# A change to a kernel

A Trainium2 kernel in raw Bass. Each change is traced through the code before it is run; then its result is given, and at the end why.

## The inputs

The reference program's inputs, by name, type and shape:

~~~text
x: float32 [32, 64, 256]
ctx_2048: float32 [32, 64, 256]
mask_BxS2_bf1: bool [32, 64]
L0_xattn_ln1_w: float32 [256]
L0_xattn_ln1_b: float32 [256]
L0_xattn_q_w: float32 [256, 256]
L0_xattn_q_b: float32 [256]
L0_xattn_k_w: float32 [256, 256]
L0_xattn_k_b: float32 [256]
L0_xattn_v_w: float32 [256, 256]
L0_xattn_v_b: float32 [256]
L0_xattn_cproj_w: float32 [256, 256]
L0_xattn_cproj_b: float32 [256]
L0_xattn_ln2_w: float32 [256]
L0_xattn_ln2_b: float32 [256]
L0_xattn_fc_w: float32 [256, 1024]
L0_xattn_fc_b: float32 [1024]
L0_xattn_proj_w: float32 [1024, 256]
L0_xattn_proj_b: float32 [256]
~~~

## The kernel

This version passes the check below. Parts that the changes do not touch are left out, as marked.

~~~python
from contextlib import ExitStack
import numpy as np
import concourse.bass as bass
from concourse import mybir
F32 = mybir.dt.float32
F32R = mybir.dt.float32r
BF16 = mybir.dt.bfloat16
U8 = mybir.dt.uint8
ALU = mybir.AluOpType
ACT = mybir.ActivationFunctionType
AX = mybir.AxisListType
P = 128
B, S, D, H = 32, 64, 256, 16
HD = D // H
INNER = 4 * D
N = B * S
KC = D // P
MB = INNER // P
GT = 256
TT = GT // P
G = N // GT
BG = GT // S
HP = H // 2
EPS = 1e-5
SCALE = 1.0 / float(np.sqrt(np.float32(HD)))
MASKED = -(2.0 ** 100)
PARTS = 3
N_PARTS = 2
Q_SLOTS = (0, 0, 0, 1, 1, 2)
K_SLOTS = (0, 1, 2, 0, 1, 0)
MASK_ROW = HD * len(Q_SLOTS)
SCORE_ROWS = MASK_ROW + 1
SHIFT_ROWS = SCORE_ROWS + N_PARTS
# ... lines 34 to 36 left out
PAIR_OF_ONES = float(np.array([0x3F803F80], np.uint32).view(np.float32)[0])
COLS = {"ln1_w": 0, "ln1_b": 2, "q_b": 4, "k_b": 6, "v_b": 8, "ln2_w": 10, "ln2_b": 12, "fc_b": 14}
N_COLS = 14 + MB
def head_pos(h):
    return (h % 8) * 2 + h // 8
class Group:
    def __init__(self, j, c):
        self.j, self.c = j, c
        self.slot = c % 2
    def count(self, per_group, k=0):
        const = per_group * self.c + k
        if isinstance(self.j, int):
            return 2 * per_group * self.j + const
        return self.j * (2 * per_group) + const
    def loads(self, per_load, before=0):
        const = per_load * (self.c // 2 + 1 - before)
        if isinstance(self.j, int):
            return per_load * self.j + const
        return self.j * per_load + const
    def start(self):
        return self.count(GT)
def wait(eng, sem, value):
    if isinstance(value, int) and value <= 0:
        return
    eng.wait_ge(sem, value)
def build(nc, x, ctx_t, mask, cols, cproj_b, proj_b, q_w, k_w, v_w, cproj_w, fc_w, proj_w, out):
    x_v = x.rearrange("(g t p) d -> g p t d", p=P, t=TT)
    ctx_v = ctx_t.rearrange("(k p) n -> p k n", p=P)
    x_rows = x.rearrange("(t p) d -> p t d", p=P)
    out_rows = out.rearrange("(t p) d -> p t d", p=P)
    with ExitStack() as stack:
        def sb(name, shape, dt=F32):
            return stack.enter_context(nc.sbuf_tensor(name, shape, dt))
        def psum(name, shape, dt=F32):
            return stack.enter_context(nc.psum_tensor(name, shape, dt))
        def sem(name):
            return stack.enter_context(nc.semaphore(name))
        names = ("q", "k", "v", "c")
        w_raw = {n: sb(f"w_raw_{n}", [P, KC, D]) for n in names}
        w_hi = {n: sb(f"w_hi_{n}", [P, KC, D], F32R) for n in names}
        w_lo = {n: sb(f"w_lo_{n}", [P, KC, D], F32R) for n in names}
        fc_raw = sb("fc_raw", [P, KC, INNER])
        fc_hi = sb("fc_hi", [P, KC, INNER], F32R)
        fc_lo = sb("fc_lo", [P, KC, INNER], F32R)
        proj_raw = sb("proj_raw", [P, MB, D])
        proj_hi = sb("proj_hi", [P, MB, D], F32R)
        proj_lo = sb("proj_lo", [P, MB, D], F32R)
        col = sb("col", [P, N_COLS])
        q_bias = sb("q_bias", [P, KC])
        fc_bias = sb("fc_bias", [P, MB])
        vb_rep = sb("vb_rep", [P, KC, P])
        c_bias = sb("c_bias", [P, D])
        cb_rows = sb("cb_rows", [P, D])
        pb_rows = sb("pb_rows", [P, D])
        ident = sb("ident", [P, P])
        ident_b = sb("ident_b", [P, P], BF16)
        ones_bd = sb("ones_bd", [P, 2, HD])
# ... lines 94 to 101 stand in the diff
        ctx_lo = sb("ctx_lo", [P, KC, GT], F32R)
        st1 = sb("st1", [P, TT, 6])
        mv1 = sb("mv1", [P, TT, 2])
        ve1 = sb("ve1", [P, TT])
        rs1 = sb("rs1", [P, TT])
# ... lines 107 to 113 stand in the diff
        v_bd = [sb(f"v_bd{s}", [P, BG, HP, 2, HD]) for s in range(2)]
        xb = [sb(f"xb{s}", [P, TT, D]) for s in range(2)]
        mx = [sb(f"mx{p}", [P, H]) for p in range(TT)]
        n_parts = [sb(f"n_parts{p}", [P, N_PARTS, H], BF16) for p in range(TT)]
# ... lines 118 to 130 left out
        z2_hi = sb("z2_hi", [P, KC, GT], F32R)
        z2_lo = sb("z2_lo", [P, KC, GT], F32R)
# ... lines 133 to 136 left out
        bank0 = psum("bank0", [P, 2, 256])
# ... lines 138 to 140 left out
        bank5 = psum("bank5", [P, 2, 256])
        bank6 = psum("bank6", [P, 2, 256])
        bank7 = psum("bank7", [P, 2, KC, P])
        n_t_ps = bank4[0:N_PARTS * H, 0, 0:P]
        w_loaded = {n: sem(f"w_loaded_{n}") for n in ("q", "k", "v", "c", "fc", "proj")}
        col_loaded = sem("col_loaded")
        rows_loaded = sem("rows_loaded")
        mask_loaded = sem("mask_loaded")
        x_loaded = [sem(f"x_loaded{s}") for s in range(2)]
        ctx_loaded = [sem(f"ctx_loaded{s}") for s in range(2)]
        q_stacked = [sem(f"q_stacked{s}") for s in range(2)]
        k_stacked = [sem(f"k_stacked{s}") for s in range(2)]
        n_stacked = [sem(f"n_stacked{p}") for p in range(TT)]
# ... lines 154 to 167 stand in the diff
        v_made = sem("v_made")
        z_turned = sem("z_turned")
# ... lines 170 to 178 left out
        ctx_high = sem("ctx_high")
# ... lines 180 to 202 left out
        k_left = sem("k_left")
        q_left = sem("q_left")
# ... lines 205 to 211 left out
        ctx_split = sem("ctx_split")
        rs1_made = sem("rs1_made")
        rs2_made = sem("rs2_made")
        xb_made = sem("xb_made")
        hb_made = sem("hb_made")
        k_third = sem("k_third")
# ... lines 218 to 226 stand in the diff
            return isinstance(g.j, int) and g.count(1) >= G - 2
        def is_last(g):
            return late(g) and g.count(1) == G - 1
# ... lines 230 to 244 left out
        def _(sp):
            def stack_part(g, k, name, slots, stacks, stacked, made):
                sp.wait_ge(made[k], g.count(1, 1))
                for n in range(len(slots)):
# ... lines 249 to 259 stand in the diff
                    stack_part(g, k, "k", K_SLOTS, k_stack, k_stacked, (k_lead, k_second, k_third))
            def stack_q(g, parts=range(PARTS)):
# ... lines 262 to 279 stand in the diff
            def full_step(a, b, c, ahead=True):
                if ahead:
                    load_x(Group(a.j, a.c + 1))
                    load_ctx(Group(a.j, a.c + 1))
                sp.wait_ge(shifted, a.count(4, -4))
# ... lines 285 to 291 left out
            def load_x(g):
                wait(sp, z_made, g.count(1, -1))
                wait(sp, xb_made, g.count(1, -1))
                sp.dma_start(x_in[g.slot][:], x_rows[:, bass.ds(g.count(TT), TT), :]).then_inc(x_loaded[g.slot], 16)
            def load_ctx(g):
                wait(sp, ctx_split, g.count(1, -1))
                sp.dma_start(ctx_in[g.slot][:],
                             ctx_v[:, :, bass.ds(g.start(), GT)]).then_inc(ctx_loaded[g.slot], 16)
            def load_w(name, dst, w):
# ... lines 301 to 320 stand in the diff
                full_step(Group(0, i + 1), Group(0, i), Group(0, i - 1))
            full_step(Group(0, G - 1), Group(0, G - 2), Group(0, G - 3), ahead=False)
            store(Group(0, G - 2))
            last = Group(0, G - 1)
            for t in range(TT):
                sp.wait_ge(y_made, last.count(1, 1 + t))
                sp.dma_start(out_rows[:, last.count(TT, t), :], y[last.slot][:, t, :]).then_inc(stored[last.slot], 16)
            sp.wait_ge(stored[0], 16 * (G // 2))
            sp.wait_ge(stored[1], 16 * (G // 2 - 1 + TT))
        @block.gpsimd
        def _(pool):
            gp = nc.gpsimd
# ... lines 333 to 345 stand in the diff
            def scale_1(a):
                pool.wait_ge(var1_made, a.count(1, 1))
                wait(pool, z_made, a.count(1))
                gp.tensor_tensor(rs1[:], ve1[:], power[:], ALU.pow).then_inc(rs1_made, 1)
            def x_and_bias(a):
                pool.wait_ge(x_loaded[a.slot], a.loads(16))
# ... lines 352 to 384 stand in the diff
                row_scale(b, 1)
            def full_step(a, b, c, ahead=True):
                third_k(a)
                third_q(a)
# ... lines 389 to 406 left out
            def last_mlp(c):
                keep_hidden(c, 0)
# ... lines 409 to 418 stand in the diff
            def keep_hidden(g, p):
# ... lines 420 to 425 stand in the diff
                wait(pool, projected, g.count(2, p))
                gp.tensor_tensor(o_lo[:], o[:], o_hi[:].bitcast(F32), ALU.subtract).then_inc(o_split, 1)
            run_steps(pool, first_step, second_step, full_step, last_attention, last_mlp)
        @block.scalar
        def _(act):
            sc = nc.scalar
            def fetch_table(func):
# ... lines 433 to 447 stand in the diff
                sc.copy(n_t[p][:], n_t_ps).then_inc(n_kept, 1)
            def stack_maxima(g, p):
                act.wait_ge(n_kept, g.count(2, p + 1))
                act.dma_start(q_stack[g.slot][SCORE_ROWS:SHIFT_ROWS, :, P * p:P * p + P], n_t[p][:]) \
                   .then_inc(n_stacked[p], 16)
            def exp(g, p):
                wait(act, weighed, g.count(2, p - 1))
                for s in range(2):
                    act.wait_ge(shifted, g.count(4, 2 * p + s + 1))
                    sc.activation(probs[p][:, 4 * s:4 * s + 4, :, :],
                                  scores[:, s, :].rearrange("p (h b q) -> p h b q", h=4, b=2),
                                  ACT.Exp, scale=SCALE).then_inc(exped, 1)
            def o_lead(g, p):
                act.wait_ge(o_made, g.count(2, p + 1))
                wait(act, projected, g.count(2, p))
                sc.copy(o_hi[:], o[:]).then_inc(o_high, 1)
            def chunk(g, m):
                act.wait_ge(fc_made, g.count(4, m + 1))
                for h in range(2):
                    last = sc.activation(gelu[:, 2 * m + h, :], fc_bank(g, m)[:, h, :], ACT.Gelu_apprx_tanh,
                                         bias=fc_bias[:, 2 * m + h:2 * m + h + 1])
                last.then_inc(gelued, 1)
            def high(dst, src, count):
# ... lines 471 to 480 stand in the diff
                act.wait_ge(v_made, a.count(1, 1))
                if zeroed:
                    act.wait_ge(v_zeroed, 2)
                wait(act, weighed, a.count(2, -2))
# ... lines 485 to 492 left out
            def high_of_z(a):
                act.wait_ge(z_turned, a.count(1, 1))
                wait(act, q_made, a.count(1))
                high(z_hi, bank1, z_high)
            def lead_k(a):
                lead(a, "k", k_made, bank0, col[:, COLS["k_b"]:COLS["k_b"] + KC], k_stacked, 16 * LOADS_K, k_lead)
            def lead_q(a):
                lead(a, "q", q_made, bank1, q_bias, q_stacked, 16 * LOADS_Q, q_lead)
            def second_k(a):
# ... lines 502 to 562 stand in the diff
                second_q(a)
                exp(b, 1)
                fetch_table(ACT.Gelu_apprx_tanh)
                if first_full(c):
                    act.wait_ge(bias_ready, 3)
# ... lines 568 to 597 left out
                    chunk(c, m)
            run_steps(act, first_step, second_step, full_step, last_attention, last_mlp)
# ... lines 600 to 609 stand in the diff
                dve.wait_ge(scored, g.count(2, p + 1))
                ve.reduce_max(mx[p][:], scores[:, :, :].rearrange("p s (h k) -> p (s h) k", k=S),
                              AX.X).then_inc(maxed, 1)
                dve.wait_ge(maxed, g.count(2, p + 1))
                wait(dve, n_turned, g.count(2, p - 1))
                lead, rest = [n_parts[p][:, k, :].rearrange("p (i w) -> p w i", w=2) for k in range(N_PARTS)]
                m = mx[p][:].rearrange("p (w i) -> p w i", w=2)
                ve.tensor_scalar(lead, m, -1.0, None, ALU.mult).then_inc(n_lead, 1)
                dve.wait_ge(n_lead, g.count(2, p + 1))
                ve.scalar_tensor_tensor(rest, m, -1.0, lead, ALU.mult, ALU.subtract).then_inc(n_split, 1)
            def hidden(g, p):
                bank = (bank1, bank5)[p]
# ... lines 622 to 626 left out
                ve.bn_stats(st2[:, p, :], hid[:, p, :]).then_inc(st2_made, 1)
            def variance2(g, p):
                dve.wait_ge(st2_made, g.count(2, p + 1))
                carry_wait()
                ve.bn_aggr(mv2[:, p, :], st2[:, p, :]).then_inc(mv2_made, 1)
                dve.wait_ge(mv2_made, g.count(2, p + 1))
                ve.tensor_scalar(ve2[:, p:p + 1], mv2[:, p, 1:2], EPS, None, ALU.add).then_inc(var2_made, 1)
            def normal2(g, p):
                dve.wait_ge(rs2_made, g.count(2, p + 1))
                wait(dve, z2_turned, g.count(1))
                ve.tensor_scalar(z2[:, p, :], hid[:, p, :], mv2[:, p, 0:1], rs2[:, p:p + 1],
                                 ALU.subtract, ALU.mult).then_inc(z2_made, 1)
            def left(g, n, lead, bank, bias, second, rest_made):
                dve.wait_ge(lead, g.count(1, 1))
# ... lines 641 to 647 stand in the diff
                ve.reciprocal(recip[:], bank7[:, 1, :, :]).then_inc(recip_made, 1)
                dve.wait_ge(recip_made, g.count(2, p + 1))
                wait(dve, o_split, g.count(2, p))
                ve.tensor_tensor(o[:], bank7[:, 0, :, :], recip[:], ALU.mult).then_inc(o_made, 1)
            def output(c):
                dve.wait_ge(mlp_made, c.count(1, 1))
                dve.wait_ge(hb_made, c.count(2, 2))
                wait(dve, stored[c.slot], c.loads(16, before=1))
                bank = bank4 if late(c) else bank6
                ve.tensor_tensor(y[c.slot][:], bank[:], hb[c.slot][:], ALU.add).then_inc(y_made, 1)
            def parts_of(g, m):
                dve.wait_ge(gelued, g.count(4, m + 1))
                wait(dve, mlp_made, g.count(1))
                ve.tensor_copy(g_hi[:, 2 * m:2 * m + 2, :], gelu[:, 2 * m:2 * m + 2, :]).then_inc(g_high, 1)
# ... lines 662 to 664 left out
            def stats1(a):
                dve.wait_ge(x_loaded[a.slot], a.loads(16))
                for t in range(TT):
                    last = ve.bn_stats(st1[:, t, :], x_in[a.slot][:, t, :])
                last.then_inc(st1_made, 1)
            def variance1(a):
                dve.wait_ge(st1_made, a.count(1, 1))
                carry_wait()
                for t in range(TT):
                    last = ve.bn_aggr(mv1[:, t, :], st1[:, t, :])
                last.then_inc(mv1_made, 1)
                dve.wait_ge(mv1_made, a.count(1, 1))
                ve.tensor_scalar(ve1[:], mv1[:, :, 1], EPS, None, ALU.add).then_inc(var1_made, 1)
            def normal1(a):
                dve.wait_ge(rs1_made, a.count(1, 1))
                wait(dve, z_turned, a.count(1))
                for t in range(TT):
                    last = ve.tensor_scalar(z[:, t, :], x_in[a.slot][:, t, :], mv1[:, t, 0:1], rs1[:, t:t + 1],
                                            ALU.subtract, ALU.mult)
                last.then_inc(z_made, 1)
            def left_k(a):
                left(a, "k", k_lead, bank0, col[:, COLS["k_b"]:COLS["k_b"] + KC], k_third, k_left)
            def left_q(a):
                left(a, "q", q_lead, bank1, q_bias, q_third, q_left)
            def rest_of_z(a):
                dve.wait_ge(z_high, a.count(1, 1))
# ... lines 691 to 775 stand in the diff
                outputs(b, 0)
# ... lines 777 to 821 left out
        def _(pe):
            mm = nc.tensor.matmul
            def three_pass(out_ap, a_hi, a_lo, b_hi, b_lo, first, last):
                mm(out_ap, a_hi, b_hi, start=first, stop=False, skip_group_check=True)
                mm(out_ap, a_lo, b_hi, start=False, stop=False, skip_group_check=True)
                return mm(out_ap, a_hi, b_lo, start=False, stop=last, skip_group_check=True)
            def by_feature(bank, name, r_hi, r_lo):
                for m in range(KC):
                    cols_m = slice(P * m, P * m + P)
                    for k in range(KC):
                        last = three_pass(bank[:, m, :], w_hi[name][:, k, cols_m], w_lo[name][:, k, cols_m],
                                          r_hi[:, k, :], r_lo[:, k, :], m == 0 and k == 0, k == KC - 1)
                return last
# ... lines 835 to 853 left out
            def turn_maxima(g, p):
                pe.wait_ge(n_split, g.count(2, p + 1))
                if p:
                    pe.wait_ge(n_kept, g.count(2, 1))
                mm(n_t_ps, n_parts[p][:].rearrange("p k h -> p (k h)"), ident_b[:], start=True, stop=True,
                   skip_group_check=True).then_inc(n_turned, 1)
            def shift(g, p):
# ... lines 861 to 866 left out
                for s in range(2):
                    for i in range(4):
                        for b in range(2):
                            rows = slice(S * (2 * p + b), S * (2 * p + b) + S)
                            for par in range(2):
                                pos = head_pos(2 * (4 * s + i) + par)
                                last = mm(scores[S * par:S * par + S, s, P * i + S * b:P * i + S * b + S],
                                          k[0:SHIFT_ROWS, pos, rows], q[0:SHIFT_ROWS, pos, rows],
                                          start=True, stop=True,
                                          skip_group_check=True)
                    last.then_inc(shifted, 1)
            def weigh(g, p):
# ... lines 879 to 891 left out
            def project(g, p, g_next):
                pe.wait_ge(o_split, g.count(2, p + 1))
                if p == 0:
                    if g_next is not None:
                        pe.wait_ge(q_left, g_next.count(1, 1))
                    bank = bank1
                else:
                    bank = bank5
# ... lines 900 to 903 left out
            def fc_chunk(g, m):
                bank = fc_bank(g, m)
                for h in range(2):
                    cols_m = slice(P * (2 * m + h), P * (2 * m + h) + P)
                    for k in range(KC):
                        last = three_pass(bank[:, h, :], fc_hi[:, k, cols_m], fc_lo[:, k, cols_m],
                                          z2_hi[:, k, :], z2_lo[:, k, :], h == 0 and k == 0, k == KC - 1)
                last.then_inc(fc_made, 1)
# ... lines 912 to 931 stand in the diff
                pe.wait_ge(z2_made, c.count(2, 2))
                turn(bank0, z2).then_inc(z2_turned, 1)
            def make_q(a):
                pe.wait_ge(z_split, a.count(1, 1))
                by_feature(bank1, "q", z_hi, z_lo).then_inc(q_made, 1)
            def column_sums(out_cols, w_name_raw, vec, blocks):
                for m in blocks:
                    for k in range(KC):
                        last = mm(out_cols[:, m:m + 1], w_name_raw[:, k, P * m:P * m + P],
                                  col[:, COLS[vec] + k:COLS[vec] + k + 1],
# ... lines 942 to 965 stand in the diff
                score(g, 0)
            def mlp(g, m, t):
                rows = slice(P * t, P * t + P)
# ... lines 969 to 978 left out
                return last
# ... lines 980 to 1017 stand in the diff
                turn_maxima(b, 1)
                make_q(a)
                shift(b, 0)
                make_v(a, 0)
                pe.wait_ge(k_left, a.count(1, 1))
                turn_z2(c)
# ... lines 1024 to 1029 stand in the diff
                fc_chunk(c, 1)
                pe.wait_ge(gelued, c.count(4, 1))
                fc_chunk(c, 2)
                weigh(b, 1)
                pe.wait_ge(gelued, c.count(4, 2))
# ... lines 1035 to 1040 stand in the diff
                pe.wait_ge(gelued, c.count(4, 4))
                project(b, 1, a)
                turn_maxima(a, 0)
# ... lines 1044 to 1111 left out
~~~

## The check

Each version is built for the chip and then run in the instruction-level simulator with its race detector on. The run must end, and the outputs must be finite and agree with the reference within bounds. A version can fail by a data race, a semaphore race, a deadlock, NaN or inf, wrong values, a read of memory that it has not written, or a refusal by the build. The simulator fills memory that was never written with NaN and refuses most reads of bytes that still belong to an earlier tile. The race detector takes semaphore waits and drains, with what follows from them, as order. Queue order serves between TensorE's matmuls and transposes, except in the row-tile case below; on another engine it does not order a compute instruction's write after an earlier compute instruction's read, whatever the distance. It also counts as data races, when nothing orders them, two engines on one PSUM bank and 32-partition quadrant, reads included; two matmuls from different row tiles of one tiling mode into one bank and quadrant; and two Pool instructions in which different Q7 cores both read or both write the same 16 partitions, the cores being counted from each operand's start partition. A wait on an engine's compute instruction covers its earlier compute instructions. Most reads of SBUF or PSUM bytes last written under another tensor's name are refused, padding included.

## Change 1, to the kernel above

~~~diff
--- before.py
+++ after.py
@@ -94,8 +94,9 @@
         wait_carrier = sb("wait_carrier", [1, 1])
         table_scratch = sb("table_scratch", [1, 1])
         power = sb("power", [P, TT])
-        mask_u8 = sb("mask_u8", [1, N], U8)
-        mask_row = sb("mask_row", [1, N], BF16)
+        mask_u8 = sb("mask_u8", [G, GT], U8)
+        mask_rows = sb("mask_rows", [G, GT], BF16)
+        one_rows = sb("one_rows", [SHIFT_ROWS - MASK_ROW, GT], BF16)
         x_in = [sb(f"x_in{s}", [P, TT, D]) for s in range(2)]
         ctx_in = [sb(f"ctx_in{s}", [P, KC, GT]) for s in range(2)]
         ctx_hi = sb("ctx_hi", [P, KC, GT], F32R)
@@ -107,7 +108,8 @@
         z = sb("z", [P, TT, D])
         z_hi = sb("z_hi", [P, KC, GT], F32R)
         z_lo = sb("z_lo", [P, KC, GT], F32R)
-        part = {(n, k): sb(f"part_{n}{k}", [P, KC, GT], BF16) for n in "qk" for k in range(PARTS)}
+        part = {(n, k): [sb(f"part_{n}{k}{s}", [P, KC, GT], BF16) for s in range(2)]
+                for n in "qk" for k in range(PARTS)}
         rest = {n: sb(f"rest_{n}", [P, KC, GT]) for n in "qk"}
         q_stack = [sb(f"q_stack{s}", [P, H, GT], BF16) for s in range(2)]
         k_stack = [sb(f"k_stack{s}", [P, H, GT], BF16) for s in range(2)]
@@ -154,14 +156,15 @@
         stored = [sem(f"stored{s}") for s in range(2)]
         idents_zeroed = sem("idents_zeroed")
         idents_ready = sem("idents_ready")
+        one_rows_set = sem("one_rows_set")
         ones_zeroed = sem("ones_zeroed")
         ones_ready = sem("ones_ready")
         stacks_set = [sem(f"stacks_set{s}") for s in range(2)]
         v_zeroed = sem("v_zeroed")
         mask_ready = sem("mask_ready")
         vb_repeated = sem("vb_repeated")
-        w_high = sem("w_high")
-        w_split = sem("w_split")
+        w_high = {n: sem(f"w_high_{n}") for n in ("q", "k", "v", "c", "fc", "proj")}
+        w_split = {n: sem(f"w_split_{n}") for n in ("q", "k", "v", "c", "fc", "proj")}
         bias_summed = sem("bias_summed")
         bias_ready = sem("bias_ready")
         k_made = sem("k_made")
@@ -218,9 +221,8 @@
         q_third = sem("q_third")
         o_split = sem("o_split")
         block = stack.enter_context(nc.Block())
-        def set_stack(eng, s, stacks):
-            eng.memset(stacks[s][MASK_ROW:SHIFT_ROWS, :, :].rearrange("p h t -> p (h t)").bitcast(F32), PAIR_OF_ONES) \
-               .then_inc(stacks_set[s], 1)
+        def ctx_parts(a):
+            return (z2_hi, z2_lo) if a.c == 1 else (ctx_hi, ctx_lo)
         def first_full(c):
             return c.c == 0
         def late(g):
@@ -249,11 +251,11 @@
                     if slots[n] == k:
                         sp.dma_start(stacks[g.slot][HD * n:HD * (n + 1), :, :]
                                      .rearrange("r (h m) t -> r h (m t)", m=KC),
-                                     part[name, k][:].rearrange("p m t -> p (m t)")) \
+                                     part[name, k][g.slot][:].rearrange("p m t -> p (m t)")) \
                           .then_inc(stacked[g.slot], 16)
             def stack_mask(g):
                 sp.dma_start(k_stack[g.slot][MASK_ROW:MASK_ROW + 1, :, :],
-                             mask_row[0:1, bass.ds(g.start(), GT)].unsqueeze(1).broadcast_to([1, H, GT])) \
+                             mask_rows[g.c:g.c + 1, :].unsqueeze(1).broadcast_to([1, H, GT])) \
                   .then_inc(k_stacked[g.slot], 16)
             def stack_k(g, parts=range(PARTS)):
                 for k in parts:
@@ -262,18 +264,29 @@
                 for k in parts:
                     stack_part(g, k, "q", Q_SLOTS, q_stack, q_stacked, (q_lead, q_second, q_third))
             def first_step(a):
-                stack_k(a)
-                sp.wait_ge(stacks_set[0], 1)
+                stack_k(a, (0,))
+                stack_q(a, (0,))
+                for k in (1, 2):
+                    stack_k(a, (k,))
+                    stack_q(a, (k,))
+                sp.wait_ge(stacks_set[0], 16)
                 sp.wait_ge(mask_ready, 1)
-                stack_mask(a)
-                stack_q(a)
-            def second_step(a, b):
-                stack_k(a)
-                sp.wait_ge(stacks_set[1], 1)
                 stack_mask(a)
                 load_x(Group(0, 2))
                 load_ctx(Group(0, 2))
-                stack_q(a)
+                load_w("c", w_raw["c"], cproj_w)
+                load_row(cb_rows, cproj_b)
+                load_w("fc", fc_raw, fc_w)
+            def second_step(a, b):
+                sp.wait_ge(stacks_set[1], 16)
+                stack_mask(a)
+                stack_k(a, (0,))
+                stack_q(a, (0,))
+                for k in (1, 2):
+                    stack_k(a, (k,))
+                    stack_q(a, (k,))
+                load_row(pb_rows, proj_b)
+                load_w("proj", proj_raw, proj_w)
             def store(c):
                 sp.wait_ge(y_made, c.count(1, 1))
                 sp.dma_start(out_rows[:, bass.ds(c.count(TT), TT), :], y[c.slot][:]).then_inc(stored[c.slot], 16)
@@ -301,20 +314,13 @@
                 sp.dma_start(dst[:], w.rearrange("(k p) n -> p k n", p=P)).then_inc(w_loaded[name], 16)
             def load_row(dst, v):
                 sp.dma_start(dst[:], v.rearrange("(a n) -> a n", a=1).broadcast_to([P, D])).then_inc(rows_loaded, 16)
-            load_ctx(Group(0, 0))
-            load_w("k", w_raw["k"], k_w)
             load_x(Group(0, 0))
+            load_w("q", w_raw["q"], q_w)
+            sp.dma_start(col[:], cols[:, :]).then_inc(col_loaded, 16)
             load_w("v", w_raw["v"], v_w)
-            sp.dma_start(col[:], cols[:, :]).then_inc(col_loaded, 16)
-            load_w("q", w_raw["q"], q_w)
-            sp.dma_start(mask_u8[:], mask.rearrange("(a n) -> a n", a=1)).then_inc(mask_loaded, 16)
-            load_w("c", w_raw["c"], cproj_w)
-            load_row(cb_rows, cproj_b)
-            load_w("fc", fc_raw, fc_w)
-            load_row(pb_rows, proj_b)
+            load_x(Group(0, 1))
             load_ctx(Group(0, 1))
-            load_x(Group(0, 1))
-            load_w("proj", proj_raw, proj_w)
+            sp.dma_start(mask_u8[:], mask.rearrange("(g t) -> g t", t=GT)).then_inc(mask_loaded, 16)
             first_step(Group(0, 0))
             second_step(Group(0, 1), Group(0, 0))
             for i in range(1, G - 2):
@@ -333,13 +339,13 @@
             gp.memset(ident[:], 0.0).then_inc(idents_zeroed, 1)
             gp.memset(ident_b[:], 0.0).then_inc(idents_zeroed, 1)
             gp.memset(power[:], -0.5)
+            gp.memset(one_rows[:], 1.0).then_inc(one_rows_set, 1)
             pool.wait_ge(idents_zeroed, 2)
             for t in (ident, ident_b):
                 gp.affine_select(out=t[:], in_=t[:], compare_op=ALU.not_equal, fill=1.0, base=0,
                                  pattern=[[-1, P]], channel_multiplier=1).then_inc(idents_ready, 1)
             def rest_of_ctx(a):
                 pool.wait_ge(ctx_loaded[a.slot], a.loads(16))
-                wait(pool, v_made, a.count(1))
                 pool.wait_ge(ctx_high, a.count(1, 1))
                 gp.tensor_tensor(ctx_lo[:], ctx_in[a.slot][:], ctx_hi[:].bitcast(F32),
                                  ALU.subtract).then_inc(ctx_split, 1)
@@ -352,33 +358,33 @@
                 wait(pool, hid_made, a.count(2, -2))
                 gp.tensor_tensor(xb[a.slot][:], x_in[a.slot][:],
                                  c_bias[:].unsqueeze(1).broadcast_to([P, TT, D]), ALU.add).then_inc(xb_made, 1)
-            def set_stacks(s, before):
-                pool.wait_ge(before, 1)
-                set_stack(gp, s, k_stack)
-                set_stack(gp, s, q_stack)
-                pool.wait_ge(stacks_set[s], 2)
+            def rest_of_w(name):
+                pool.wait_ge(w_high[name], 1)
+                gp.tensor_tensor(w_lo[name][:], w_raw[name][:], w_hi[name][:].bitcast(F32),
+                                 ALU.subtract).then_inc(w_split[name], 1)
             def third_k(a):
                 third(a, "k", k_second, k_stacked, 16 * LOADS_K, k_third)
             def third_q(a):
                 third(a, "q", q_second, q_stacked, 16 * LOADS_Q, q_third)
             def first_step(a):
+                for bd in v_bd:
+                    gp.memset(bd[:], 0.0).then_inc(v_zeroed, 1)
                 pool.wait_ge(idents_ready, 2)
+                pool.wait_ge(v_zeroed, 2)
                 scale_1(a)
-                set_stacks(0, rs1_made)
+                rest_of_w("v")
+                scale_1(Group(0, 1))
                 third_k(a)
-                gp.memset(v_bd[0][:], 0.0).then_inc(v_zeroed, 1)
-                scale_1(Group(0, 1))
-                gp.memset(v_bd[1][:], 0.0).then_inc(v_zeroed, 1)
                 third_q(a)
-                set_stacks(1, q_third)
             def second_step(a, b):
                 third_k(a)
+                third_q(a)
+                rest_of_ctx(Group(0, 2))
+                rest_of_w("c")
+                scale_1(Group(0, 2))
                 pool.wait_ge(bias_ready, 2)
                 x_and_bias(b)
-                third_q(a)
                 x_and_bias(a)
-                rest_of_ctx(Group(0, 2))
-                scale_1(Group(0, 2))
                 rest_of_o(b, 0)
                 rest_of_o(b, 1)
                 row_scale(b, 0)
@@ -409,10 +415,9 @@
                 keep_hidden(c, 1)
             def third(g, n, second, stacked, per_load, made):
                 pool.wait_ge(second, g.count(1, 1))
-                before = Group(g.j, g.c - 1)
-                if not (isinstance(g.j, int) and g.c == 0):
-                    wait(pool, stacked[before.slot], before.loads(per_load))
-                gp.tensor_tensor(part[n, 2][:], rest[n][:], part[n, 1][:], ALU.subtract).then_inc(made, 1)
+                wait(pool, stacked[g.slot], g.loads(per_load, before=1))
+                gp.tensor_tensor(part[n, 2][g.slot][:], rest[n][:], part[n, 1][g.slot][:],
+                                 ALU.subtract).then_inc(made, 1)
             def row_scale(g, p):
                 pool.wait_ge(var2_made, g.count(2, p + 1))
                 gp.tensor_tensor(rs2[:, p:p + 1], ve2[:, p:p + 1], power[:, 0:1], ALU.pow).then_inc(rs2_made, 1)
@@ -420,6 +425,7 @@
                 pool.wait_ge(hid_made, g.count(2, p + 1))
                 if p == 0:
                     wait(pool, y_made, g.count(1, -1))
+                pool.wait_ge(rows_loaded, 32)
                 gp.tensor_tensor(hb[g.slot][:, p, :], hid[:, p, :], pb_rows[:], ALU.add).then_inc(hb_made, 1)
             def rest_of_o(g, p):
                 pool.wait_ge(o_high, g.count(2, p + 1))
@@ -433,15 +439,13 @@
                 sc.activation(table_scratch[:], power[0:1, 0:1], func)
             def lead(g, n, made, bank, bias, stacked, per_load, first):
                 act.wait_ge(made, g.count(1, 1))
-                before = Group(g.j, g.c - 1)
-                if not (isinstance(g.j, int) and g.c == 0):
-                    wait(act, stacked[before.slot], before.loads(per_load))
+                wait(act, stacked[g.slot], g.loads(per_load, before=1))
                 for m in range(KC):
-                    last = sc.activation(part[n, 0][:, m, :], bank[:, m, :], ACT.Identity, bias=bias[:, m:m + 1])
+                    last = sc.activation(part[n, 0][g.slot][:, m, :], bank[:, m, :], ACT.Identity, bias=bias[:, m:m + 1])
                 last.then_inc(first, 1)
             def second(g, n, left, made):
                 act.wait_ge(left, g.count(1, 1))
-                sc.copy(part[n, 1][:], rest[n][:]).then_inc(made, 1)
+                sc.copy(part[n, 1][g.slot][:], rest[n][:]).then_inc(made, 1)
             def keep_maxima(g, p):
                 act.wait_ge(n_turned, g.count(2, p + 1))
                 wait(act, n_stacked[p], g.count(16))
@@ -471,10 +475,13 @@
                 sc.copy(dst[:], src[:]).then_inc(count, 1)
             def high_of_ctx(a):
                 act.wait_ge(ctx_loaded[a.slot], a.loads(16))
-                wait(act, v_made, a.count(1))
-                high(ctx_hi, ctx_in[a.slot], ctx_high)
+                if a.c > 1:
+                    act.wait_ge(v_made, 1 if a.c == 2 else a.c)
+                high(ctx_parts(a)[0], ctx_in[a.slot], ctx_high)
             def high_of_z2(c):
                 act.wait_ge(z2_turned, c.count(1, 1))
+                if first_full(c):
+                    act.wait_ge(v_made, 2)
                 wait(act, fc_made, c.count(4))
                 high(z2_hi, bank0, z2_high)
             def keep_v(a, zeroed=False):
@@ -502,61 +509,71 @@
                 second(a, "k", k_left, k_second)
             def second_q(a):
                 second(a, "q", q_left, q_second)
+            def set_stack(s, stacks):
+                act.dma_start(stacks[s][MASK_ROW:SHIFT_ROWS, :, :],
+                              one_rows[:].unsqueeze(1).broadcast_to([SHIFT_ROWS - MASK_ROW, H, GT])) \
+                   .then_inc(stacks_set[s], 16)
+            def scaled_high(name, dst, src, scale):
+                for k in range(KC):
+                    last = sc.activation(dst[:, k, :], src[:, k, :], ACT.Copy,
+                                         scale=col[:, COLS[scale] + k:COLS[scale] + k + 1])
+                last.then_inc(w_high[name], 1)
             def first_step(a):
+                act.dma_start(ctx_in[0][:], ctx_v[:, :, 0:GT]).then_inc(ctx_loaded[0], 16)
+                act.dma_start(w_raw["k"][:], k_w.rearrange("(k p) n -> p k n", p=P)).then_inc(w_loaded["k"], 16)
+                act.wait_ge(one_rows_set, 1)
+                for s in range(2):
+                    set_stack(s, k_stack)
+                    set_stack(s, q_stack)
+                high_of_ctx(a)
                 act.wait_ge(w_loaded["k"], 16)
-                high(w_hi["k"], w_raw["k"], w_high)
-                high_of_ctx(a)
+                high(w_hi["k"], w_raw["k"], w_high["k"])
                 act.wait_ge(w_loaded["q"], 16)
                 act.wait_ge(col_loaded, 16)
-                for k in range(KC):
-                    w1 = col[:, COLS["ln1_w"] + k:COLS["ln1_w"] + k + 1]
-                    last = sc.activation(w_hi["q"][:, k, :], w_raw["q"][:, k, :], ACT.Copy, scale=w1)
-                last.then_inc(w_high, 1)
+                scaled_high("q", w_hi["q"], w_raw["q"], "ln1_w")
+                high_of_z(a)
                 act.wait_ge(w_loaded["v"], 16)
-                high(w_hi["v"], w_raw["v"], w_high)
+                high(w_hi["v"], w_raw["v"], w_high["v"])
+                high_of_ctx(Group(0, 1))
                 lead_k(a)
-                high_of_z(a)
-                second_k(a)
                 act.wait_ge(bias_ready, 1)
                 lead_q(a)
-                high_of_ctx(Group(0, 1))
+                second_k(a)
                 second_q(a)
+                high_of_z(Group(0, 1))
                 keep_v(a, zeroed=True)
             def second_step(a, b):
                 lead_k(a)
-                high_of_z(a)
+                lead_q(a)
                 second_k(a)
+                high_of_ctx(Group(0, 2))
+                second_q(a)
+                keep_v(a, zeroed=True)
                 act.wait_ge(w_loaded["c"], 16)
-                high(w_hi["c"], w_raw["c"], w_high)
-                act.wait_ge(w_loaded["fc"], 16)
-                for k in range(KC):
-                    w2 = col[:, COLS["ln2_w"] + k:COLS["ln2_w"] + k + 1]
-                    sc.activation(fc_hi[:, k, :], fc_raw[:, k, :], ACT.Copy, scale=w2).then_inc(w_high, 1)
-                lead_q(a)
-                second_q(a)
-                act.wait_ge(w_loaded["proj"], 16)
-                high(proj_hi, proj_raw, w_high)
+                high(w_hi["c"], w_raw["c"], w_high["c"])
                 act.wait_ge(idents_ready, 2)
                 fetch_table(ACT.Exp)
                 keep_maxima(b, 0)
                 stack_maxima(b, 0)
-                keep_v(a, zeroed=True)
                 keep_maxima(b, 1)
                 stack_maxima(b, 1)
-                high_of_ctx(Group(0, 2))
+                act.wait_ge(w_loaded["fc"], 16)
+                scaled_high("fc", fc_hi, fc_raw, "ln2_w")
                 exp(b, 0)
                 exp(b, 1)
+                act.wait_ge(w_loaded["proj"], 16)
+                high(proj_hi, proj_raw, w_high["proj"])
                 o_lead(b, 0)
-                o_lead(b, 1)
                 keep_maxima(a, 0)
                 stack_maxima(a, 0)
+                o_lead(b, 1)
                 high_of_z(Group(0, 2))
             def full_step(a, b, c, ahead=True):
                 fetch_table(ACT.Exp)
                 lead_k(a)
                 keep_maxima(b, 1)
+                stack_maxima(b, 1)
                 lead_q(a)
-                stack_maxima(b, 1)
                 exp(b, 0)
                 second_k(a)
                 high_of_z2(c)
@@ -600,10 +617,17 @@
         @block.vector
         def _(dve):
             ve = nc.vector
-            def rest_of_w(name, count):
-                dve.wait_ge(w_high, count)
+            def rest_of_w(name):
+                dve.wait_ge(w_high[name], 1)
                 ve.tensor_tensor(w_lo[name][:], w_raw[name][:], w_hi[name][:].bitcast(F32),
-                                 ALU.subtract).then_inc(w_split, 1)
+                                 ALU.subtract).then_inc(w_split[name], 1)
+            def rest_of_scaled(name, lo, raw, hi, scale):
+                dve.wait_ge(w_high[name], 1)
+                for k in range(KC):
+                    last = ve.scalar_tensor_tensor(lo[:, k, :], raw[:, k, :],
+                                                   col[:, COLS[scale] + k:COLS[scale] + k + 1],
+                                                   hi[:, k, :].bitcast(F32), ALU.mult, ALU.subtract)
+                last.then_inc(w_split[name], 1)
             def carry_wait():
                 ve.memset(wait_carrier[:], 0.0)
             def maxima(g, p):
@@ -641,7 +665,7 @@
                 wait(dve, second, g.count(1))
                 for m in range(KC):
                     last = ve.scalar_tensor_tensor(rest[n][:, m, :], bank[:, m, :], bias[:, m:m + 1],
-                                                   part[n, 0][:, m, :], ALU.add, ALU.subtract)
+                                                   part[n, 0][g.slot][:, m, :], ALU.add, ALU.subtract)
                 last.then_inc(rest_made, 1)
             def outputs(g, p):
                 dve.wait_ge(weighed, g.count(2, p + 1))
@@ -691,85 +715,74 @@
                 wait(dve, q_made, a.count(1))
                 ve.tensor_tensor(z_lo[:], bank1[:], z_hi[:].bitcast(F32), ALU.subtract).then_inc(z_split, 1)
             def rest_of_ctx(a):
+                hi, lo = ctx_parts(a)
                 dve.wait_ge(ctx_high, a.count(1, 1))
-                wait(dve, v_made, a.count(1))
-                ve.tensor_tensor(ctx_lo[:], ctx_in[a.slot][:], ctx_hi[:].bitcast(F32),
-                                 ALU.subtract).then_inc(ctx_split, 1)
+                ve.tensor_tensor(lo[:], ctx_in[a.slot][:], hi[:].bitcast(F32), ALU.subtract).then_inc(ctx_split, 1)
             def rest_of_z2(c):
                 dve.wait_ge(z2_high, c.count(1, 1))
                 wait(dve, fc_made, c.count(4))
                 ve.tensor_tensor(z2_lo[:], bank0[:], z2_hi[:].bitcast(F32), ALU.subtract).then_inc(z2_split, 1)
             def first_step(a):
-                rest_of_w("k", 1)
-                rest_of_ctx(a)
-                stats1(a)
-                variance1(a)
-                dve.wait_ge(col_loaded, 16)
-                ve.tensor_copy(vb_rep[:], col[:, COLS["v_b"]:COLS["v_b"] + KC].unsqueeze(2)
-                               .broadcast_to([P, KC, P])).then_inc(vb_repeated, 1)
                 ve.memset(ones_bd[:], 0.0).then_inc(ones_zeroed, 1)
                 dve.wait_ge(ones_zeroed, 1)
                 for w in range(2):
                     ve.memset(ones_bd[S * w:S * w + S, w, :], 1.0).then_inc(ones_ready, 1)
+                stats1(a)
+                variance1(a)
+                rest_of_ctx(a)
                 normal1(a)
-                dve.wait_ge(w_high, 2)
-                for k in range(KC):
-                    w1 = col[:, COLS["ln1_w"] + k:COLS["ln1_w"] + k + 1]
-                    last = ve.scalar_tensor_tensor(w_lo["q"][:, k, :], w_raw["q"][:, k, :], w1,
-                                                   w_hi["q"][:, k, :].bitcast(F32), ALU.mult, ALU.subtract)
-                last.then_inc(w_split, 1)
-                left_k(a)
+                rest_of_w("k")
+                rest_of_scaled("q", w_lo["q"], w_raw["q"], w_hi["q"], "ln1_w")
                 rest_of_z(a)
-                rest_of_w("v", 3)
                 dve.wait_ge(bias_summed, 1)
                 ve.tensor_tensor(q_bias[:], bank7[:, 0, 0, 0:KC], col[:, COLS["q_b"]:COLS["q_b"] + KC],
                                  ALU.add).then_inc(bias_ready, 1)
-                dve.wait_ge(mask_loaded, 16)
-                ve.tensor_scalar(mask_row[:], mask_u8[:], 1.0, -MASKED, ALU.subtract,
-                                 ALU.mult).then_inc(mask_ready, 1)
                 stats1(Group(0, 1))
                 variance1(Group(0, 1))
+                left_k(a)
+                normal1(Group(0, 1))
+                rest_of_ctx(Group(0, 1))
                 left_q(a)
-                rest_of_ctx(Group(0, 1))
-                normal1(Group(0, 1))
-                dve.wait_ge(bias_summed, 2)
-                dve.wait_ge(rows_loaded, 32)
-                ve.tensor_tensor(c_bias[:], bank5[:, 0, :], cb_rows[:], ALU.add).then_inc(bias_ready, 1)
+                dve.wait_ge(mask_loaded, 16)
+                ve.tensor_scalar(mask_rows[:], mask_u8[:], 1.0, -MASKED, ALU.subtract,
+                                 ALU.mult).then_inc(mask_ready, 1)
+                ve.tensor_copy(vb_rep[:], col[:, COLS["v_b"]:COLS["v_b"] + KC].unsqueeze(2)
+                               .broadcast_to([P, KC, P])).then_inc(vb_repeated, 1)
+                rest_of_z(Group(0, 1))
             def second_step(a, b):
                 left_k(a)
-                rest_of_z(a)
-                rest_of_w("c", 4)
-                for k in range(KC):
-                    w2 = col[:, COLS["ln2_w"] + k:COLS["ln2_w"] + k + 1]
-                    dve.wait_ge(w_high, 5 + k)
-                    ve.scalar_tensor_tensor(fc_lo[:, k, :], fc_raw[:, k, :], w2, fc_hi[:, k, :].bitcast(F32),
-                                            ALU.mult, ALU.subtract).then_inc(w_split, 1)
                 left_q(a)
                 maxima(b, 0)
-                maxima(b, 1)
                 stats1(Group(0, 2))
                 variance1(Group(0, 2))
+                maxima(b, 1)
                 normal1(Group(0, 2))
-                dve.wait_ge(w_high, 7)
-                ve.tensor_tensor(proj_lo[:], proj_raw[:], proj_hi[:].bitcast(F32), ALU.subtract).then_inc(w_split, 1)
+                dve.wait_ge(bias_summed, 2)
+                dve.wait_ge(rows_loaded, 16)
+                ve.tensor_tensor(c_bias[:], bank5[:, 0, :], cb_rows[:], ALU.add).then_inc(bias_ready, 1)
+                rest_of_scaled("fc", fc_lo, fc_raw, fc_hi, "ln2_w")
                 outputs(b, 0)
+                maxima(a, 0)
+                outputs(b, 1)
                 dve.wait_ge(bias_summed, 3)
                 ve.tensor_tensor(fc_bias[:], bank5[:, 1, 0:MB], col[:, COLS["fc_b"]:COLS["fc_b"] + MB],
                                  ALU.add).then_inc(bias_ready, 1)
-                outputs(b, 1)
-                maxima(a, 0)
                 hidden(b, 0)
                 variance2(b, 0)
                 maxima(a, 1)
-                rest_of_z(Group(0, 2))
                 hidden(b, 1)
                 variance2(b, 1)
+                rest_of_z(Group(0, 2))
             def full_step(a, b, c, ahead=True):
                 normal2(c, 0)
                 left_k(a)
                 normal2(c, 1)
                 left_q(a)
                 rest_of_z2(c)
+                if first_full(c):
+                    dve.wait_ge(w_high["proj"], 1)
+                    ve.tensor_tensor(proj_lo[:], proj_raw[:], proj_hi[:].bitcast(F32),
+                                     ALU.subtract).then_inc(w_split["proj"], 1)
                 if ahead:
                     stats1(Group(a.j, a.c + 1))
                     variance1(Group(a.j, a.c + 1))
@@ -912,20 +925,25 @@
             def make_k(a):
                 pe.wait_ge(ctx_split, a.count(1, 1))
                 wait(pe, z2_split, a.count(1, -2))
-                by_feature(bank0, "k", ctx_hi, ctx_lo).then_inc(k_made, 1)
+                if 0 < a.c < 3:
+                    pe.wait_ge(k_left, a.c)
+                by_feature(bank0, "k", *ctx_parts(a)).then_inc(k_made, 1)
             def make_v(a, t):
                 if t == 0:
                     if 0 < a.c < 3:
                         pe.wait_ge(v_kept, a.count(1))
                     wait(pe, y_made, a.count(1, -2))
                 rows = slice(P * t, P * t + P)
+                hi, lo = ctx_parts(a)
                 for k in range(KC):
-                    last = three_pass(bank6[:, t, :], ctx_hi[:, k, rows], ctx_lo[:, k, rows],
+                    last = three_pass(bank6[:, t, :], hi[:, k, rows], lo[:, k, rows],
                                       w_hi["v"][:, k, :], w_lo["v"][:, k, :], t == 0 and k == 0, k == KC - 1)
                 if t == TT - 1:
                     last.then_inc(v_made, 1)
             def turn_z(a):
                 pe.wait_ge(z_made, a.count(1, 1))
+                if a.c == 1:
+                    pe.wait_ge(q_left, 1)
                 wait(pe, hid_made, a.count(2, -3))
                 turn(bank1, z).then_inc(z_turned, 1)
             def turn_z2(c):
@@ -942,24 +960,18 @@
                                   start=(m == 0 and k == 0), stop=(k == KC - 1), skip_group_check=True)
                 return last
             def first_step(a):
-                pe.wait_ge(w_split, 1)
-                make_k(a)
-                pe.wait_ge(idents_ready, 2)
-                turn_z(a)
                 pe.wait_ge(col_loaded, 16)
                 pe.wait_ge(w_loaded["q"], 16)
                 column_sums(bank7[:, 0, 0, 0:KC], w_raw["q"], "ln1_b", range(KC)).then_inc(bias_summed, 1)
-                pe.wait_ge(w_split, 2)
+                pe.wait_ge(idents_ready, 2)
+                turn_z(a)
+                pe.wait_ge(w_split["k"], 1)
+                make_k(a)
+                pe.wait_ge(w_split["q"], 1)
                 make_q(a)
-                pe.wait_ge(w_split, 3)
+                pe.wait_ge(w_split["v"], 1)
                 make_v(a, 0)
                 make_v(a, 1)
-                pe.wait_ge(w_loaded["c"], 16)
-                pe.wait_ge(vb_repeated, 1)
-                for k in range(KC):
-                    last = mm(bank5[:, 0, :], vb_rep[:, k, :], w_raw["c"][:, k, :], start=(k == 0),
-                              stop=(k == KC - 1), skip_group_check=True)
-                last.then_inc(bias_summed, 1)
             def first_score(g):
                 pe.wait_ge(k_stacked[g.slot], g.loads(16 * LOADS_K))
                 pe.wait_ge(q_stacked[g.slot], g.loads(16 * LOADS_Q))
@@ -980,38 +992,42 @@
             def share_of_fc_bias(blocks):
                 return column_sums(bank5[:, 1, 0:MB], fc_raw, "ln2_b", blocks)
             def second_step(a, b):
+                turn_z(a)
                 make_k(a)
-                turn_z(a)
+                make_q(a)
+                make_v(a, 0)
+                make_v(a, 1)
+                pe.wait_ge(stacks_set[0], 32)
+                first_score(b)
+                make_k(Group(0, 2))
+                pe.wait_ge(w_loaded["c"], 16)
+                pe.wait_ge(vb_repeated, 1)
+                for k in range(KC):
+                    last = mm(bank5[:, 0, :], vb_rep[:, k, :], w_raw["c"][:, k, :], start=(k == 0),
+                              stop=(k == KC - 1), skip_group_check=True)
+                last.then_inc(bias_summed, 1)
+                turn_maxima(b, 0)
+                score(b, 1)
                 pe.wait_ge(w_loaded["fc"], 16)
                 pe.wait_ge(bias_ready, 2)
                 share_of_fc_bias(range(0, MB // 2))
-                make_q(a)
-                pe.wait_ge(stacks_set[0], 2)
-                first_score(b)
-                make_v(a, 0)
-                turn_maxima(b, 0)
-                score(b, 1)
-                make_v(a, 1)
-                share_of_fc_bias(range(MB // 2, 3 * MB // 4))
                 turn_maxima(b, 1)
                 shift(b, 0)
-                share_of_fc_bias(range(3 * MB // 4, MB)).then_inc(bias_summed, 1)
+                share_of_fc_bias(range(MB // 2, MB)).then_inc(bias_summed, 1)
                 shift(b, 1)
                 pe.wait_ge(v_kept, 1)
                 pe.wait_ge(ones_ready, 2)
                 weigh(b, 0)
-                make_k(Group(0, 2))
+                pe.wait_ge(stacks_set[1], 32)
+                first_score(a)
+                weigh(b, 1)
+                pe.wait_ge(w_split["c"], 1)
+                project(b, 0, a)
+                turn_maxima(a, 0)
+                score(a, 1)
                 pe.wait_ge(bias_ready, 3)
-                weigh(b, 1)
-                pe.wait_ge(w_split, 4)
-                project(b, 0, a)
-                pe.wait_ge(stacks_set[1], 2)
-                first_score(a)
                 project(b, 1, a)
-                turn_maxima(a, 0)
                 turn_z(Group(0, 2))
-                score(a, 1)
-                pe.wait_ge(w_split, 7)
             def full_step(a, b, c, ahead=True):
                 if not first_full(c):
                     make_k(a)
@@ -1024,6 +1040,8 @@
                 make_v(a, 1)
                 shift(b, 1)
                 pe.wait_ge(z2_split, c.count(1, 1))
+                if first_full(c):
+                    pe.wait_ge(w_split["fc"], 1)
                 fc_chunk(c, 0)
                 weigh(b, 0)
                 pe.wait_ge(hid_made, c.count(2, 2))
@@ -1035,6 +1053,8 @@
                 fc_chunk(c, 3)
                 project(b, 0, a)
                 pe.wait_ge(v_kept, a.count(1, 1))
+                if first_full(c):
+                    pe.wait_ge(w_split["proj"], 1)
                 mlp_chunks(c, (0,))
                 first_score(a)
                 mlp_chunks(c, (1,))
~~~

### Trace

**Step 1. Hunks in order.**
- The mask becomes `mask_u8`/`mask_rows` [8, 256]. `one_rows` is a new [3, 256] BF16 buffer.
- `part[n, k]` gets two slots. `w_high`/`w_split` become one semaphore per weight, and `one_rows_set` is new.
- `ctx_parts` sends group 1's context to `z2_hi`/`z2_lo`.
- SP: `stack_mask` reads row `g.c`. `first_step` and `second_step` are reordered. The loads of x(2), ctx(2), c, cb_rows and fc move to the end of `first_step`, and pb_rows and proj to the end of `second_step`. The prologue is reordered.
- Pool: `one_rows` memset, early `v_bd` memsets, `rest_of_w("v")` and `rest_of_w("c")`. In `second_step`, `rest_of_ctx(2)` and `scale_1(2)` now stand before `x_and_bias(b)`. `third` waits on its own slot, and `hb` waits for rows.
- ACT: set_stack by DMA, `scaled_high`, new step orders.
- DVE: `rest_of_scaled`, mask on 8 partitions, new step orders.
- PE: extra `k_left`/`q_left` waits, reordered steps, and per-weight split waits.

**Step 2. Mask and ones shapes.** MASK_ROW is 16*6 = 96 and SHIFT_ROWS is 99, so `one_rows` has 3 partitions, matching stack rows 96..98. `mask_rows` holds N = 2048 as 8 x 256. Both printed mask calls use row 0 or 1. `mask_ready` is waited for on SP before either read. `act.wait_ge(one_rows_set, 1)` covers the ones. These operands are legal.

**Step 3. Does `power` exist before `scale_1` reads it?** The memset of `power` precedes the `v_bd` memsets on Pool. `pool.wait_ge(v_zeroed, 2)` waits on later Pool instructions and so covers it. This closes.

**Step 4. First step by hand.**
- ACT does `high_of_ctx(0)`, high k, scaled q, then waits for `z_turned` 1.
- DVE does stats, variance and ctx rest, then waits for `rs1_made` 1. Pool delivers it after `var1_made` 1. DVE then makes z.
- PE turns z, then makes k, q and v. Pool splits v.
- ACT takes ctx(1) into `z2_hi`, then leads k and q. DVE runs left_k, normal1(1) with `rs1_made` 2 from `scale_1(Group(0, 1))`, ctx(1), and left_q.
- PE turns z(1) after `q_left` 1. The mask reaches `mask_ready` 1.

No cycle appears, and SP reaches the end of its stacking.

**Step 5. Does the single wait on `stacks_set[0]` name one DMA?** ACT issues ones into `k_stack[0]` and then into `q_stack[0]`, each adding 16 to `stacks_set[0]`. Both can be in flight. SP waits for 16 and then overwrites row 96 of `k_stack[0]`. The Trainium skill's DMA page says the engines finish independently, so two DMAs in flight on one semaphore can fill each other's count, and completion is not FIFO per issuing engine. A count of 16 therefore does not strictly prove the k copy. `rows_loaded` 16 with cb_rows and pb_rows has the same form. This is a real hazard. Whether the detector raises it depends on how it orders two DMAs of one queue, which the printed text leaves open.

**Step 6. SP's tail of `first_step`.** After the mask it calls `load_x(Group(0, 2))`. The definition is outside every hunk, and the line offset of 13 is equal on both sides of it, so it stands:
`wait(sp, z_made, g.count(1, -1))` and `wait(sp, xb_made, g.count(1, -1))`.
For c = 2, `count(1, -1)` = 1*2 - 1 = 1. Both waits demand 1. `z_made` 1 arrives in step 4. Who gives `xb_made` 1?

**Step 7. The producer of `xb_made`.** The printed increment is in `x_and_bias`, on Pool. Its first call is `x_and_bias(b)` in `second_step`. The new order there is `third_k(a)`, `third_q(a)`, `rest_of_ctx(Group(0, 2))`, `rest_of_w("c")`, `scale_1(Group(0, 2))`, `pool.wait_ge(bias_ready, 2)`, `x_and_bias(b)`.

- `rest_of_ctx(Group(0, 2))` begins with `pool.wait_ge(ctx_loaded[a.slot], a.loads(16))`. `loads(16)` for c = 2 is 16*(1+1) = 32 on `ctx_loaded[0]`.
- The first 16 come from ACT's load of group 0. The second 16 come from `load_ctx(Group(0, 2))`, which SP issues only after `load_x(Group(0, 2))`.
- SP is held there by `xb_made` >= 1, and Pool is held before the instruction that increments it.

Pool may be held earlier still. `third_k(Group(0, 1))` waits for `k_second` 2, which needs PE's make_k(1) and ACT's lead_k(1). Either way it does not reach `x_and_bias(b)`.

**Step 8. Could another path break the cycle?**
- `rest_of_w("c")` needs `w_high["c"]`, which needs `w_loaded["c"]`. That load is SP's, behind `load_x(2)`.
- `scale_1(2)` needs `var1_made` 3, which needs `x_loaded[0]` 32, which is the blocked load itself.
- `bias_ready` 2 needs `c_bias`, which reads `cb_rows` and the bank5 product of `w_raw["c"]`. Both come from SP after `load_x(2)`.

So at least four separate waits ahead of `x_and_bias(b)` depend on the blocked SP queue. In the version before, c and cb_rows loaded in the prologue and `x_and_bias(b)` stood ahead of `rest_of_ctx(2)`, so `xb_made` 1 came without the x(2) load. The moved lines remove both escapes.

**Step 9. Remaining places, briefly.**
- Group 1's `z2_hi`/`z2_lo` are written by ACT and DVE before PE reads them through `ctx_split` 2. `high_of_z2` adds `v_made` 2 before reuse.
- `make_k(1)` waits for `k_left` 1 before bank0 is rewritten.
- `third` and `lead` on two slots wait for `loads(..., before=1)`, which is 0 for c = 0 and 1, and is skipped.
- The lines of `keep_v` that are left out are not judged.

**Step 10. Weighing.** Two findings stand. The shared-count wait on `stacks_set[0]` lies earlier on SP, but its report depends on how DMA completions are ordered by the detector. The circle SP `load_x(Group(0, 2))` -> `xb_made` 1 -> Pool `x_and_bias(b)` -> `ctx_loaded[0]` 32 -> SP holds on every schedule. The forecast is that the run will stop with SP and Pool waiting on each other. A semaphore race is the lesser alternative.

Verdict before the run: it deadlocks (chance of passing: 2 in 100).

### Result

The version failed with a semaphore race.

~~~text
SemaphoreRace: SP (I-78) waits for semaphore $126 stacks_set0 >= 16, which can be met by Activation (I-542) (incremented it to 16) and also by Activation (I-543) (incremented it to 32): on hardware the wait may pass after either.
~~~

## Trying a fix

Step 5 found it: I-542 and I-543 are the k and q copies sharing stacks_set0, so >= 16 names neither. SP must wait for 32, likewise on stacks_set[1]. The circle of steps 6 to 8 needs x_and_bias(b) and c_bias ahead of group 2's x.

~~~diff
--- before.py
+++ after.py
@@ -270,8 +270,7 @@
                     stack_k(a, (k,))
                     stack_q(a, (k,))
-                sp.wait_ge(stacks_set[0], 16)
+                sp.wait_ge(stacks_set[0], 32)
                 sp.wait_ge(mask_ready, 1)
                 stack_mask(a)
-                load_x(Group(0, 2))
                 load_ctx(Group(0, 2))
                 load_w("c", w_raw["c"], cproj_w)
@@ -279,5 +278,5 @@
                 load_w("fc", fc_raw, fc_w)
             def second_step(a, b):
-                sp.wait_ge(stacks_set[1], 16)
+                sp.wait_ge(stacks_set[1], 32)
                 stack_mask(a)
                 stack_k(a, (0,))
@@ -286,4 +285,5 @@
                     stack_k(a, (k,))
                     stack_q(a, (k,))
+                load_x(Group(0, 2))
                 load_row(pb_rows, proj_b)
                 load_w("proj", proj_raw, proj_w)
@@ -382,7 +382,7 @@
                 rest_of_ctx(Group(0, 2))
                 rest_of_w("c")
-                scale_1(Group(0, 2))
                 pool.wait_ge(bias_ready, 2)
                 x_and_bias(b)
+                scale_1(Group(0, 2))
                 x_and_bias(a)
                 rest_of_o(b, 0)
@@ -754,11 +754,11 @@
                 left_q(a)
                 maxima(b, 0)
+                dve.wait_ge(bias_summed, 2)
+                dve.wait_ge(rows_loaded, 16)
+                ve.tensor_tensor(c_bias[:], bank5[:, 0, :], cb_rows[:], ALU.add).then_inc(bias_ready, 1)
                 stats1(Group(0, 2))
                 variance1(Group(0, 2))
                 maxima(b, 1)
                 normal1(Group(0, 2))
-                dve.wait_ge(bias_summed, 2)
-                dve.wait_ge(rows_loaded, 16)
-                ve.tensor_tensor(c_bias[:], bank5[:, 0, :], cb_rows[:], ALU.add).then_inc(bias_ready, 1)
                 rest_of_scaled("fc", fc_lo, fc_raw, fc_hi, "ln2_w")
                 outputs(b, 0)
~~~

A wait for 32 counts both copies of each slot. Now c, cb_rows, group 1's stacks, c_bias and x_and_bias(b) need no x of group 2, so load_x(Group(0, 2)) can pass. The pb_rows load stays behind its xb_made wait, so its increment follows the wait for rows_loaded 16. The risk is a wait in left-out lines, such as score or weigh, or another race that the first message hid. Chance of passing: 72 in 100.

The patched version passed the check.

The pass confirms both waits for 32 and the new order together. It tried no hunk alone, so the circle was never seen in a run, and the patched version was not run on a chip. The patch cures the fault. It gives up the early `load_x(Group(0, 2))`, and it puts `x_and_bias(b)` before that group's `scale_1` and `c_bias` before its `stats1`. The sum also makes SP wait for the q fill, which `stack_mask` does not need.

## Why change 1 failed

The Trainium skill's DMA page gives the rule: two DMAs in flight on one semaphore fill each other's count, and only the full total proves that both landed. By that page's rule for the engine count, three partitions likely give k = 3, so the issuing sequencer posts 13 at once for each DMA. Two make 26, which passes 16 with no data landed. Late fills could then overwrite the mask row, so a chip is exposed too (not run). The `mask_ready` wait that follows does not order the fills, since DVE raises `mask_ready` without waiting for them.

The earlier kernel waited for 1 from Pool memsets, compute instructions of one engine that add 1 each, with the k fill first.

The trace in hindsight. Step 10 went wrong. Step 5 had found the fault, but said its report "depends on how it orders two DMAs of one queue, which the printed text leaves open". It was not open: the DMA page denies FIFO completion per issuing engine. Step 10 then ranked the circle first because it "holds on every schedule", although SP meets `sp.wait_ge(stacks_set[0], 16)` before `load_x(Group(0, 2))`.

The circle of steps 6 to 8 follows from the printed lines, but no run showed it. The patched version lacks it.

Step 5's claim that `rows_loaded` 16 "has the same form" is false. SP issues the pb_rows load only after the `xb_made` wait of `load_x(Group(0, 2))`. That wait needs `bias_ready` 2, which is set after DVE's `rows_loaded` wait. The failing version would not reach pb_rows at all, and the patched version keeps this order.

To carry over. A DMA that is ordered after the wait need not be counted. Rank such a wait by where its queue meets it.
